# A change to a kernel

A Trainium2 kernel in raw Bass. Each change is traced through the code before it is run; then its result is given, and at the end why.

## The inputs

The reference program's inputs, by name, type and shape:

~~~text
x: float32 [64, 64, 256]
cond_256: float32 [64, 64]
L0_cond_norm_w: float32 [256, 64]
L0_cond_up_w: float32 [2048, 256]
L0_cond_down_w: float32 [256, 1024]
L1_cond_attn_gamma_w: float32 [256, 64]
L1_cond_attn_beta_w: float32 [256, 64]
L1_cond_W_q: float32 [256, 256]
L1_cond_W_k: float32 [256, 256]
L1_cond_W_v: float32 [256, 256]
L1_cond_W_o: float32 [256, 256]
L1_cond_attn_alpha_w: float32 [256, 64]
L1_cond_ffn_gamma_w: float32 [256, 64]
L1_cond_ffn_beta_w: float32 [256, 64]
L1_cond_gate_w: float32 [1024, 256]
L1_cond_hidden_w: float32 [1024, 256]
L1_cond_out_w: float32 [256, 1024]
L1_cond_out_b: float32 [256]
L1_cond_ffn_alpha_w: float32 [256, 64]
L2_cond_Wd: float32 [128, 256]
L2_cond_bd: float32 [128]
L2_cond_Wu: float32 [256, 128]
L2_cond_bu: float32 [256]
L2_cond_Wdd: float32 [32768, 64]
L2_cond_bdd: float32 [32768]
L2_cond_Wdu: float32 [32768, 64]
L2_cond_bdu: float32 [32768]
L3_cond_weight: float32 [256]
L3_cond_bias: float32 [256]
L3_cond_lin_w: float32 [256, 64]
L3_cond_lin_b: float32 [256]
~~~

## The kernel

This version passes the check below. Parts that the changes do not touch are left out, as marked.

~~~python
from contextlib import ExitStack
import concourse.bass as bass
from concourse import mybir
FP32 = mybir.dt.float32
FP32R = mybir.dt.float32r
BF16 = mybir.dt.bfloat16
ALU = mybir.AluOpType
ACT = mybir.ActivationFunctionType
AX = mybir.AxisListType
P = 128
B, L, D, C = 64, 64, 256, 64
T = B * L
DH = D // P
FF = 1024
FC = FF // P
HEADS, HD = 16, 16
BN = 128
# ... lines 18 to 28 left out
GT3, GB3 = 512, 512 // L
GEN_N = 2 * DH * BN
GEN_CALLS = P // 4
SLOT = GB3 * GEN_N
SPLITS = ((0, 0), (0, 1), (1, 0))
class Step:
    def __init__(self, t, k, n, turns=0):
        self.t, self.k, self.n, self.turns = t, k, n, turns
    def live(self, lag):
        return not isinstance(self.t, int) or 0 <= self.t - lag < self.n
    def first(self):
        return isinstance(self.t, int) and self.t == 0
    def last(self, lag):
        return isinstance(self.t, int) and self.t - lag == self.n - 1
    def first_tile(self, lag):
        return isinstance(self.t, int) and self.t == lag
    def at(self, lag):
        return self.t - lag if lag else self.t
    def turn(self, lag, ring):
        return (self.t - lag - self.slot(lag, ring)) // ring + 1
    def slot(self, lag, ring):
        return (self.k - lag) % ring
def pipeline(eng, n, lags, unroll, body, start=0, stop=None):
    first = max(unroll, lags + 1)
    turns = (n - first) // unroll
    for t in range(start, first):
        body(Step(t, t % unroll, n))
    if turns > 0:
        with eng.Fori(0, turns) as i:
            for k in range(first, first + unroll):
                body(Step(i * unroll + k, k % unroll, n, i))
    for t in range(first + max(turns, 0) * unroll, n + lags if stop is None else stop):
        body(Step(t, t % unroll, n))
def wait(eng, sem, count):
    if not isinstance(count, int) or count > 0:
        eng.wait_ge(sem, count)
def hold(eng, passed):
    eng.sem_inc(passed, 1)
def program(nc, io, out):
    with ExitStack() as ctx:
        def sb(name, shape, dt=FP32, c=ctx):
            return c.enter_context(nc.sbuf_tensor(name, shape, dt))
        bank = [ctx.enter_context(nc.psum_tensor(f"bank{i}", [P, 512], FP32)) for i in range(8)]
        core = dict(
# ... lines 73 to 75 left out
            ones=sb("ones", [P, P]),
            ident=sb("ident", [P, P]),
            ident_bf=sb("ident_bf", [P, P], BF16),
            vecs=sb("vecs", [P, 16]),
            rstd0=sb("rstd0", [P, T // P]),
            wscale=sb("wscale", [P, 4]),
# ... lines 82 to 85 left out
        core["mlp_sems"] = {n: ctx.enter_context(nc.semaphore("m_" + n)) for n in "xn_done h_done h_hi_done h_ready".split()}
# ... lines 87 to 95 left out
        adapter_w = nc.dram_tensor("adapter_w", [B, P * GEN_N], FP32, kind="Internal").ap()
        base_w = nc.dram_tensor("base_w", [2, P // 2 * GEN_N], FP32, kind="Internal").ap()
        slot_loaded = [ctx.enter_context(nc.semaphore(f"slot_loaded{i}")) for i in range(T // GT3)]
# ... lines 99 to 108 left out
V_OUTB, V_BD, V_BU, V_LNW, V_LNB, V_LINB, V_EVEN, V_ODD = 0, 2, 3, 5, 7, 9, 11, 12
def prologue(nc, io, core, bank, up, downq):
    NCH = 8
    CH = T // NCH
    UP = 2 * FF // 4
    x, cond, vecs, wscale = core["x"], core["cond"], core["vecs"], core["wscale"]
    with ExitStack() as c:
        def sb(name, shape, dt=FP32):
            return c.enter_context(nc.sbuf_tensor(name, shape, dt))
        def sem(name):
            return c.enter_context(nc.semaphore(name))
# ... lines 120 to 123 left out
        sq = core["stat"][:, 0:2 * DH * CH].rearrange("p (i h t) -> p i h t", i=2, h=DH)
        sq_sum = core["stat"][:, 2 * DH * CH:2 * (DH + 1) * CH].rearrange("p (i t) -> p i t", i=2)
# ... lines 126 to 135 left out
        def _(sp):
            sp.dma_start(cond_t[:], io["cond_t"]).then_inc(loaded_small, 16)
            sp.dma_start(cond_w[:], io["cond_w"]).then_inc(loaded_small, 16)
            sp.dma_start(vecs[:, 0:13], io["vecs"]).then_inc(loaded_small, 16)
# ... lines 140 to 147 left out
        def _(pool):
            nc.gpsimd.memset(core["ones"][:], 1.0).then_inc(pool_done, 1)
            for i in range(NCH):
# ... lines 151 to 153 left out
                nc.gpsimd.tensor_tensor(sq_sum[:, i % 2, :], sq[:, i % 2, 0, :], sq[:, i % 2, 1, :], ALU.add).then_inc(squares_summed, 1)
        @block.tensor
        def _(pe):
# ... lines 157 to 164 left out
            for i in range(NCH):
# ... lines 166 to 171 left out
                if i == 4:
                    pe.wait_ge(down_sum, 1)
                    nc.tensor.matmul(bank[3][:, 0:1], core["ones"][:], wscale[:, 0:1], start=True, stop=True).then_inc(down_total, 1)
        @block.scalar
        def _(act):
            for i in range(NCH):
# ... lines 178 to 180 left out
                nc.scalar.activation(sq[:, i % 2, :, :], x[:, :, i * CH:(i + 1) * CH], ACT.Square).then_inc(squares, 1)
# ... lines 182 to 184 left out
                if i == 3:
                    act.wait_ge(loaded_small, 64)
                    act.wait_ge(cond_ready, 1)
                    for h in range(DH):
                        nc.scalar.activation(cond[:, TAR, h, :], bank[1][:, (3 * DH + h) * B:(3 * DH + h + 1) * B], ACT.Tanh,
                                             bias=vecs[:, V_LINB + h:V_LINB + h + 1]).then_inc(act_step, 1)
# ... lines 191 to 193 left out
            nc.scalar.activation(core["rstd0"][:], bank[2][:, 0:T // P], ACT.Ln, scale=1.0 / D,
                                 bias=wscale[:, 3:4]).then_inc(act_step, 1)
            act.wait_ge(act_step, 3)
            nc.scalar.activation(core["rstd0"][:], core["rstd0"][:], ACT.Exp, scale=-0.5).then_inc(act_step, 1)
        @block.vector
        def _(ve):
# ... lines 200 to 221 left out
            nc.vector.tensor_reduce(wscale[:, 0:1], down_f[:], AX.X, ALU.add, apply_absolute_value=True).then_inc(down_sum, 1)
# ... lines 223 to 229 left out
def attention_rstd(nc, act, core, t):
    S = core["att_sems"]
    st = core["stat"][:, bass.ds(t * GT1, GT1)]
    nc.scalar.activation(st, st, ACT.Ln, scale=1.0 / D, bias=core["wscale"][:, 3:4]).then_inc(S["ln_done"], 1)
    act.wait_ge(S["ln_done"], t + 1)
    hold(act, S["passed"])
    nc.scalar.activation(st, st, ACT.Exp, scale=-0.5).then_inc(S["rstd_done"], 1)
def attention_input(nc, pool, core, t, k, part):
    x, cond, stat, h, S = core["x"], core["cond"], core["stat"], core["att_in"], core["att_sems"]
# ... lines 239 to 242 left out
    if part == 0:
        pool.wait_ge(S["rstd_done"], t + 1)
        wait(pool, S["h_ready"], t)
        nc.gpsimd.tensor_tensor(h[:], x[:, :, bass.ds(t * GT1, GT1)], stat[:, bass.ds(t * GT1, GT1)].unsqueeze(1).to_broadcast([P, DH, GT1]),
                                ALU.mult).then_inc(S["xn_done"], 1)
    elif part == 1:
        pool.wait_ge(S["xn_done"], 2 * t + 1)
        nc.gpsimd.tensor_tensor(hb, hb, of_batches(GAMMA1), ALU.mult).then_inc(S["xn_done"], 1)
        pool.wait_ge(S["xn_done"], 2 * t + 2)
        nc.gpsimd.tensor_tensor(hb, hb, of_batches(BETA1), ALU.add).then_inc(S["h_done"], 1)
    else:
        pool.wait_ge(S["h_hi_done"], t + 1)
        nc.gpsimd.tensor_tensor(lo, h[:], hi.bitcast(FP32), ALU.subtract).then_inc(S["h_ready"], 1)
def attention_input_high(nc, act, core, t, k):
    S = core["att_sems"]
    act.wait_ge(S["h_done"], t + 1)
    nc.scalar.activation(core["att_parts"][0][k], core["att_in"][:], ACT.Copy).then_inc(S["h_hi_done"], 1)
def layer0(nc, io, core, bank, up, downq):
    N = T // P
    BT = P // L
    x, cond, stat, wscale = core["x"], core["cond"], core["stat"], core["wscale"]
    WCH = W1 // N
    with ExitStack() as c:
        def sb(name, shape, dt=FP32):
            return c.enter_context(nc.sbuf_tensor(name, shape, dt))
        def sem(name):
            return c.enter_context(nc.semaphore(name))
# ... lines 270 to 277 left out
        sq, sq_sum = sb("sq0", [P, 2, DH, P]), sb("sq0_sum", [P, 2, P])
# ... lines 279 to 286 left out
        yt_ready, x_done, sq_done, ss_ready, ss_done = (sem("yt_ready"), sem("x_done"), sem("sq_done"),
# ... lines 288 to 290 left out
        passed, sq_sum_done = sem("passed"), sem("sq_sum_done")
        block = c.enter_context(nc.Block())
        @block.sync
        def _(sp):
            def body(s):
                wait(sp, w1_lo_done, s.at(3))
                sp.dma_start(stage[:, s.slot(0, 4), :], io["w1_t"][:, bass.ds(s.at(0) * WCH, WCH)]).then_inc(
# ... lines 298 to 300 left out
        def _(pool):
            def split_tile(s):
# ... lines 303 to 305 left out
                nc.gpsimd.tensor_tensor(xs[:, k].rearrange("p h (b l) -> p h b l", b=BT),
                                        x[:, :, bass.ds(t * P, P)].rearrange("p h (b l) -> p h b l", b=BT),
                                        cond[:, NORM, :, bass.ds(t * BT, BT)].unsqueeze(3).to_broadcast([P, DH, BT, L]),
                                        ALU.mult).then_inc(xs_done, 1)
# ... lines 310 to 314 left out
            def body(s):
# ... lines 316 to 322 left out
                if s.live(3):
                    k = s.slot(3, 2)
                    pool.wait_ge(sq_done, s.at(3) + 1)
                    wait(pool, ss_ready, s.at(4))
                    nc.gpsimd.tensor_tensor(sq_sum[:, k], sq[:, k, 0], sq[:, k, 1], ALU.add).then_inc(sq_sum_done, 1)
# ... lines 328 to 334 left out
        def _(pe):
# ... lines 336 to 348 left out
            def body(s):
# ... lines 350 to 360 left out
                if s.live(4):
                    pe.wait_ge(sq_sum_done, s.at(4) + 1)
                    wait(pe, ss_done, s.at(4))
                    nc.tensor.matmul(ss_ps, core["ones"][:], sq_sum[:, s.slot(4, 2), :], start=True, stop=True).then_inc(ss_ready, 1)
                if s.live(2):
                    pe.wait_ge(y_done, s.at(2) + 1)
                    wait(pe, x_done, s.at(2))
# ... lines 368 to 378 left out
        def _(act):
            nc.scalar.preload_act_table_set("gelu_and_others")
            def body(s):
# ... lines 382 to 385 left out
                if s.live(1):
                    act.wait_ge(small_step, 4 * s.at(1) + 4)
                    wait(act, q_done, s.at(2))
                    nc.scalar.activation(rounded[:, s.slot(1, 2)], h[:, s.slot(1, 2)], ACT.Copy, bias=ROUND,
                                         scale=small[:, s.slot(1, 4), 2:3]).then_inc(round_done, 1)
                if s.live(3):
                    act.wait_ge(x_done, s.at(3) + 1)
                    wait(act, sq_sum_done, s.at(4))
                    hold(act, passed)
                    nc.scalar.activation(sq[:, s.slot(3, 2)], x[:, :, bass.ds(s.at(3) * P, P)], ACT.Square).then_inc(sq_done, 1)
                for j in range(2):
                    if s.live(0):
# ... lines 398 to 400 left out
                        nc.scalar.activation(gelu[:, j, :], bank[2 * j + 1][:, :], ACT.Gelu,
                                             scale=core["rstd0"][:, bass.ds(s.at(0), 1)]).then_inc(gelu_done, 1)
                    if j == 0 and s.live(2):
                        act.wait_ge(y_ready, s.at(2) + 1)
                        wait(act, yt_ready, s.at(2))
                        nc.scalar.activation(y[:], y_ps, ACT.Copy,
                                             scale=small[:, s.slot(2, 4), 3:4]).then_inc(y_done, 1)
# ... lines 408 to 420 left out
        def _(ve):
            def body(s):
                if s.live(3):
                    t = s.at(3)
                    ve.wait_ge(yt_ready, t + 1)
                    xt = x[:, :, bass.ds(t * P, P)]
                    nc.vector.tensor_tensor(xt, xt, yt_ps, ALU.add).then_inc(x_done, 1)
# ... lines 428 to 431 left out
                if s.live(0):
                    t, k = s.at(0), s.slot(0, 2)
                    wait(ve, round_done, s.at(1))
                    for j in range(2):
                        ve.wait_ge(gelu_done, 2 * t + j + 1)
                        nc.vector.scalar_tensor_tensor(out=h[:, k, j * 512:(j + 1) * 512], in0=bank[2 * j][:, :],
                                                       scalar=core["rstd0"][:, bass.ds(t, 1)], in1=gelu[:, j, :],
                                                       op0=ALU.mult, op1=ALU.mult).then_inc(h_done, 1)
# ... lines 440 to 444 left out
                    nc.vector.tensor_scalar(m[:, 1:2], m[:, 0:1], 1e-5, 1.0 / 127.0, ALU.max, ALU.mult).then_inc(small_step, 1)
                    ve.wait_ge(small_step, 4 * t + 2)
                    nc.vector.reciprocal(m[:, 2:3], m[:, 1:2]).then_inc(small_step, 1)
                    nc.vector.tensor_scalar(m[:, 3:4], m[:, 0:1], 1e-5, wscale[:, 0:1], ALU.max, ALU.mult).then_inc(small_step, 1)
                if s.live(4):
                    ve.wait_ge(ss_ready, s.at(4) + 1)
                    nc.vector.tensor_copy(stat[:, bass.ds(s.at(4) * P, P)], ss_ps).then_inc(ss_done, 1)
            pipeline(ve, N, 4, 4, body)
def mlp_input(nc, pool, core, t, k, parts):
    x, cond, stat, h, S = core["x"], core["cond"], core["stat"], core["mlp_in"], core["mlp_sems"]
# ... lines 455 to 458 left out
    if 0 in parts:
        wait(pool, S["h_ready"], t)
        nc.gpsimd.tensor_tensor(h[:], x[:, :, bass.ds(t * GT3, GT3)], stat[:, bass.ds(t * GT3, GT3)].unsqueeze(1).to_broadcast([P, DH, GT3]),
                                ALU.mult).then_inc(S["xn_done"], 1)
    if 1 in parts:
        pool.wait_ge(S["xn_done"], 2 * t + 1)
        nc.gpsimd.tensor_tensor(hb, hb, of_batches(GAMMA2), ALU.mult).then_inc(S["xn_done"], 1)
    if 2 in parts:
        pool.wait_ge(S["xn_done"], 2 * t + 2)
        nc.gpsimd.tensor_tensor(hb, hb, of_batches(BETA2), ALU.add).then_inc(S["h_done"], 1)
    if 3 in parts:
        pool.wait_ge(S["h_hi_done"], t + 1)
        nc.gpsimd.tensor_tensor(lo[:], h[:], hi[:].bitcast(FP32), ALU.subtract).then_inc(S["h_ready"], 1)
def mlp_input_high(nc, act, core, t, k):
    S = core["mlp_sems"]
    act.wait_ge(S["h_done"], t + 1)
    nc.scalar.activation(core["mlp_parts"][0][k][:], core["mlp_in"][:], ACT.Copy).then_inc(S["h_hi_done"], 1)
def attention_to_end(nc, io, core, bank, keep, adapter_w, base_w, slot_loaded, out):
    GTA = GT1
# ... lines 478 to 481 left out
    GTS = GT3
    GBS = GTS // L
    NS = T // GTS
    LATE = 3
    x, cond, stat, vecs, wscale = core["x"], core["cond"], core["stat"], core["vecs"], core["wscale"]
    w1 = core["w1"]
    with ExitStack() as c:
        def sb(name, shape, dt=FP32, within=keep):
            return within.enter_context(nc.sbuf_tensor(name, shape, dt))
        def sem(name):
            return c.enter_context(nc.semaphore(name))
# ... lines 493 to 495 left out
        with ExitStack() as ca:
# ... lines 497 to 505 left out
            sq = sb("sq1", [P, DH, GTA], within=ca)
# ... lines 507 to 513 left out
        slots = weight_slots(core, own, gen_space)
# ... lines 515 to 524 left out
        S = {n: sem("m_" + n) for n in names} | core["mlp_sems"]
        hyper_loaded, base_copied, made_stored = ([sem(f"m_{n}{i}") for i in range(2)]
                                                  for n in ("hyper_loaded", "base_copied", "made_stored"))
        ending = adapter_and_norm(nc, core, bank, sb, sem, S, g, silu, ya, adapter_w, slots, slot_loaded, out)
# ... lines 529 to 533 left out
        def batches(ap):
            return ap.rearrange("p h (b l) -> p h b l", b=GBA)
# ... lines 536 to 543 left out
        def calls(s):
# ... lines 545 to 547 left out
            first, chunks = {0: (0, (5, 6, 7)), 1: (3, (0, 1, 3, 4, 5, 7)), 6: (29, (0, 2, 4)), 7: (32, ())}[t]
# ... lines 549 to 554 left out
        def _(sp):
# ... lines 556 to 561 left out
            def body(s):
                if s.live(0):
                    k = s.slot(0, 2)
                    wait(sp, S["gen_done"], s.at(1))
                    sp.dma_start(hyper[:, k].rearrange("p h n -> p (h n)"),
                                 io["gen_t"][:, bass.ds(s.at(0) * 2 * GEN_N, 2 * GEN_N)]).then_inc(hyper_loaded[k], 16)
                    wait(sp, made_stored[k], 32 * (s.turn(0, 2) - 1))
                    for half in range(2):
                        sp.dma_start(made[B * half:B * (half + 1), k].rearrange("p q n -> p (q n)"),
                                     base_w[half:half + 1, bass.ds(s.at(0) * 2 * GEN_N, 2 * GEN_N)].to_broadcast([B, 2 * GEN_N])).then_inc(
                                         base_copied[k], 16)
                if s.live(1):
                    k = s.slot(1, 2)
                    sp.wait_ge(S["gen_copied"], s.at(1) + 1)
# ... lines 576 to 581 left out
            for k in range(2):
                sp.wait_ge(made_stored[k], 32 * (GEN_CALLS // 2))
            for t in range(4):
                load_weights(sp, adapter_w, slots, slot_loaded, t)
            sp.wait_ge(S["xn_done"], 2 * NS)
# ... lines 587 to 589 left out
        def _(pool):
            def normalise(s, r):
                lag = lag_of(r)
                if s.live(lag):
# ... lines 594 to 596 left out
                    nc.gpsimd.tensor_tensor(pu, pu, rec[:, r % 2, :].unsqueeze(2).to_broadcast([P, 8, L]),
                                            ALU.mult).then_inc(A["norm_done"], 1)
            def residual(s):
                if s.live(4):
                    t = s.at(4)
                    xt = x[:, :, bass.ds(t * GTA, GTA)]
                    pool.wait_ge(A["ya_done"], t + 1)
                    hold(pool, A["passed"])
                    nc.gpsimd.tensor_tensor(xt, xt, ya1[:], ALU.add).then_inc(A["x_done"], 1)
            def attention_body(s):
# ... lines 607 to 618 left out
                if s.first_tile(2):
                    pool.wait_ge(A["base_loaded"], 32)
                    nc.gpsimd.tensor_scalar(delta_bias, delta_bias, 0.1, None, ALU.mult).then_inc(A["base_done"], 1)
                    pool.wait_ge(A["base_done"], 1)
                    nc.gpsimd.tensor_tensor(base, base, delta_bias, ALU.add).then_inc(A["base_done"], 1)
            def swiglu_body(s):
                if s.live(0):
                    t = s.at(0)
                    pool.wait_ge(A["x_done"], NA)
                    pool.wait_ge(A["ss_ln_done"], NA - LATE + 1 if s.last(0) else 2 * t + 2)
                    wait(pool, S["hidden_ready"], FC * s.at(1) if s.live(2) else 0)
                    hold(pool, S["passed"])
                    mlp_input(nc, pool, core, t, s.slot(0, 2), (0, 1, 2, 3))
            nc.gpsimd.memset(vs[:], 0.0).then_inc(A["v_cleared"], 1)
            pipeline(pool, NA, 5, 2, attention_body, stop=NA)
# ... lines 634 to 636 left out
            pool.wait_ge(A["x_done"], 2)
            pool.wait_ge(A["h_ready"], NA)
# ... lines 639 to 653 left out
            pipeline(pool, NS, 2, 2, swiglu_body, start=1)
            ending["gpsimd"](pool)
        @block.tensor
        def _(pe):
            def project(s, w, ps, out_ready):
                k = s.slot(1, 2)
                for m in range(2):
                    for n, (a, b) in enumerate(SPLITS):
                        for d in range(DH):
                            last = nc.tensor.matmul(ps[:, m * GTA:(m + 1) * GTA],
                                                    w1[a][:, w + d * D + m * P:w + d * D + (m + 1) * P], ha[b][k][:, d, :],
# ... lines 665 to 672 left out
            def keys(s):
                if s.live(1):
                    pe.wait_ge(A["h_ready"], s.at(1) + 1)
                    wait(pe, A["k_done"], s.at(2) + 1 if s.live(2) else 0)
                    project(s, W1_K, bank[0], "k_ready")
            def values(s):
# ... lines 679 to 682 left out
                for pair in range(2):
                    for n, (a, b) in enumerate(SPLITS):
                        for d in range(DH):
                            last = nc.tensor.matmul(bank[1][:, pair * D:(pair + 1) * D], ha[a][k][:, d, pair * P:(pair + 1) * P],
                                                    w1[b][:, W1_V + d * D:W1_V + (d + 1) * D],
                                                    start=n == d == 0, stop=n == 2 and d == DH - 1)
                last.then_inc(A["v_ready"], 1)
            def scores(s, two):
# ... lines 691 to 697 left out
                for pair in range(2):
                    for m in range(2):
                        at = (pair * 2 + m) * P
                        for member in range(2):
                            b = pair * 2 + member
                            for r in (2 * two, 2 * two + 1):
                                rows = slice(32 * r, 32 * r + 32)
                                last = nc.tensor.matmul(bank[2 + r % 2][L * member:L * (member + 1), at:at + P],
                                                        qs[rows, k, m, b * L:(b + 1) * L],
# ... lines 707 to 709 left out
            def transposes(s, r):
# ... lines 711 to 714 left out
                pe.wait_ge(A["norm_done"], u + 1)
# ... lines 716 to 719 left out
            def weighted_values(s):
# ... lines 721 to 727 left out
                for pair in range(2):
                    for m in range(2):
                        for member in range(2):
                            b = pair * 2 + member
                            for j in range(UNITS):
                                head = (m * 4 + j) * 32
                                last = nc.tensor.matmul(o_ps[32 * j:32 * j + 32, m, b * L:(b + 1) * L],
                                                        vs[:, k, b, head:head + 32],
                                                        pt[:, k, j, pair * 2 + m, member * L:(member + 1) * L],
                                                        start=True, stop=True)
                last.then_inc(A["pv_ready"], 1)
            def squares(t):
                pe.wait_ge(A["sq_done"], t + 1)
                pe.wait_ge(A["ya_done"], t + 1)
                for d in range(DH):
                    last = nc.tensor.matmul(bank[7][:, 0:GTA], core["ones"][:], sq[:, d, :], start=d == 0, stop=d == DH - 1)
                last.then_inc(A["ss_ready"], 1)
            def output(s):
                if s.live(4):
                    pe.wait_ge(A["ot_done"], s.at(4) + 1)
                    wait(pe, A["ss_done"], s.at(5) + 1 if s.live(5) else 0)
                    for m in range(DH):
                        for n, (a, b) in enumerate(SPLITS):
                            for d in range(2):
                                last = nc.tensor.matmul(bank[7][:, m * GTA:(m + 1) * GTA],
                                                        w1[a][:, W1_O + d * D + m * P:W1_O + d * D + (m + 1) * P], ot[b][:, d, :],
# ... lines 754 to 769 left out
            def hidden_chunk(s, f):
                if not s.live(1):
                    return
                k, u = s.slot(1, 2), s.at(1) * FC + f
                if f == 0:
                    pe.wait_ge(S["h_ready"], s.at(1) + 1)
                wait(pe, S["g_done"], u - 1 if s.live(2) or f >= 2 else 0)
# ... lines 777 to 783 left out
            def out_chunk(s, f, lag):
                if not s.live(lag):
                    return
                pe.wait_ge(S["g_ready"], s.at(lag) * FC + f + 1)
                if f == 0:
                    wait(pe, S["ya_done"], DH * s.at(lag))
                for m in range(DH):
                    for n, (a, b) in enumerate(SPLITS):
                        at = W1_OUT + f * D + m * P
                        last = nc.tensor.matmul(bank[5 + m][:, :], w1[a][:, at:at + P], gs[b][:, f % 2, :],
                                                start=f == n == 0, stop=f == FC - 1 and n == 2)
                last.then_inc(S["g_used"], 1)
            def generate(s, f):
                if not s.live(1) or f not in calls(s):
                    return
                turn, first = calls(s)[f]
                k = first % 2
# ... lines 801 to 804 left out
                pe.wait_ge(hyper_loaded[k], 16 * uses_before(turn, first) + 16)
                wait(pe, S["gen_copied"], call_number(turn, first))
# ... lines 807 to 813 left out
            def swiglu_body(s, start=0):
                for f in range(start, FC):
                    hidden_chunk(s, f)
                    generate(s, f)
                    out_chunk(s, (f - 1) % FC, 1 if f else 2)
            pipeline(pe, NA, 5, 2, attention_body, stop=NA + 1)
# ... lines 820 to 824 left out
            transposes(d1, 3)
            weighted_values(d1)
            scores(d1, 1)
            pe.wait_ge(A["k_done"], NA)
            pe.wait_ge(A["v_low_done"], NA)
            pe.wait_ge(A["v_high_done"], NA)
            hidden_chunk(s1, 0)
            transposes(d1, 0)
            transposes(d1, 1)
            squares(NA - 3)
            pe.wait_ge(A["sub_done"], NA * UNITS)
            hidden_chunk(s1, 1)
            transposes(d2, 2)
            transposes(d2, 3)
            output(d2)
            weighted_values(d2)
            hidden_chunk(s1, 2)
            pe.wait_ge(A["pt_done"], NA * UNITS)
            out_chunk(s1, 0, 1)
            squares(NA - 2)
            out_chunk(s1, 1, 1)
            hidden_chunk(s1, 3)
            output(d3)
            out_chunk(s1, 2, 1)
            hidden_chunk(s1, 4)
# ... lines 850 to 856 stand in the diff
            nc.scalar.preload_act_table_set("natural_log_exp_and_others")
            def exponentials(s, r):
                if s.live(2):
                    u = s.at(2) * UNITS + r
                    act.wait_ge(A["sub_done"], u + 1)
                    nc.scalar.activation(p[:, r, :], p[:, r, :], ACT.Exp, scale=SCALE).then_inc(A["exp_done"], 1)
            def take_transposed(s, r):
                lag = lag_of(r)
                if s.live(lag):
                    u = s.at(lag) * UNITS + r
                    act.wait_ge(A["pt_ready"], u + 1)
                    if r == 0:
                        wait(act, A["pv_ready"], s.at(lag) - 1)
                    nc.scalar.activation(pt[:, s.slot(lag, 2), r], bank[5 + r % 2][:, :].rearrange("p (n q) -> p n q", n=4),
                                         ACT.Copy).then_inc(A["pt_done"], 1)
            def rstd(s):
                if s.live(5):
                    st = stat[:, bass.ds(s.at(5) * GTA, GTA)]
                    act.wait_ge(A["ss_ready"], s.at(5) + 1)
                    hold(act, A["passed"])
                    nc.scalar.activation(st, bank[7][:, 0:GTA], ACT.Ln, scale=1.0 / D, bias=wscale[:, 3:4]).then_inc(A["ss_done"], 1)
                    act.wait_ge(A["ss_done"], s.at(5) + 1)
                    hold(act, A["passed"])
                    nc.scalar.activation(st, st, ACT.Exp, scale=-0.5).then_inc(A["ss_ln_done"], 1)
            def keep_squares(t):
                act.wait_ge(A["ss_ready"], t + 1)
                nc.scalar.activation(stat[:, t * GTA:(t + 1) * GTA], bank[7][:, 0:GTA], ACT.Copy).then_inc(A["ss_done"], 1)
            def late_rstd():
                st = stat[:, (NA - LATE) * GTA:T]
                nc.scalar.preload_act_table_set("natural_log_exp_and_others")
                act.wait_ge(A["ss_done"], NA)
                nc.scalar.activation(st, st, ACT.Ln, scale=1.0 / D, bias=wscale[:, 3:4]).then_inc(A["ss_done"], 1)
                act.wait_ge(A["ss_done"], NA + 1)
                nc.scalar.activation(st, st, ACT.Exp, scale=-0.5).then_inc(A["ss_ln_done"], 1)
# ... lines 891 to 897 left out
            def take_keys(s):
                if s.live(1):
                    act.wait_ge(A["k_ready"], s.at(1) + 1)
                    wait(act, A["s_ready"], UNITS * (s.at(1) - 1) if s.live(3) else 0)
                    for parity in range(2):
                        ins = nc.scalar.activation(ks[:, s.slot(1, 2)].rearrange("p c b e k -> p (c b) e k")[:, :, parity, :],
                                                   bank[0][:, :].rearrange("p (a k) -> p a k", k=L), ACT.Copy,
                                                   scale=vecs[:, V_EVEN + parity:V_EVEN + parity + 1])
# ... lines 906 to 915 left out
            def square(s):
                if s.live(4):
                    act.wait_ge(A["x_done"], s.at(4) + 1)
                    wait(act, A["ss_ready"], s.at(4))
                    hold(act, A["passed"])
                    nc.scalar.activation(sq[:], x[:, :, bass.ds(s.at(4) * GTA, GTA)], ACT.Square).then_inc(A["sq_done"], 1)
            def attention_body(s):
                rstd(s)
                if s.live(0) and not s.first():
# ... lines 925 to 930 left out
                if s.live(0) and not s.first():
# ... lines 932 to 941 left out
            def gate(s, f):
                u = s.at(1) * FC + f
                act.wait_ge(S["gate_ready"], u + 1)
                wait(act, S["g_done"], u - 1 if s.live(2) or f >= 2 else 0)
                nc.scalar.activation(silu[:, f % 2, :], bank[2 * (f % 2)][:, :], ACT.Silu).then_inc(S["silu_done"], 1)
            def gated_high(s, f):
                u = s.at(1) * FC + f
                act.wait_ge(S["g_done"], u + 1)
                wait(act, S["g_used"], u - 1 if s.live(2) or f >= 2 else 0)
                nc.scalar.activation(gs[0][:, f % 2, :], g[:, f % 2, :], ACT.Copy).then_inc(S["g_hi_done"], 1)
            def swiglu_body(s, start=0):
                for f in range(start, FC):
                    if s.live(1):
                        gate(s, f)
                        gated_high(s, f)
                    if f == 3 and s.live(0):
                        wait(act, S["hidden_ready"], FC * s.at(1) if s.live(2) else 0)
                        mlp_input_high(nc, act, core, s.at(0), s.slot(0, 2))
                    if f == 5 and s.first_tile(2):
                        late_rstd()
            act.wait_ge(A["v_cleared"], 1)
            pipeline(act, NA, 5, 2, attention_body, stop=NA + 1)
# ... lines 964 to 998 left out
            swiglu_body(s1, 5)
            pipeline(act, NS, 2, 2, swiglu_body, start=2)
            ending["scalar"](act)
        @block.vector
        def _(ve):
            def maxima(s, r):
                if s.live(2):
# ... lines 1006 to 1012 left out
                    nc.vector.tensor_tensor(p[:, r, :].rearrange("p (a k) -> p a k", a=8), sc,
                                            mx[:, r % 2, :].unsqueeze(2).to_broadcast([P, 8, L]),
                                            ALU.subtract).then_inc(A["sub_done"], 1)
            def sums(s, r):
                lag = lag_of(r)
                if s.live(lag):
# ... lines 1019 to 1021 left out
                    nc.vector.tensor_reduce(rsum[:, r % 2, :], p[:, r, :].rearrange("p (a k) -> p a k", a=8), AX.X,
                                            ALU.add).then_inc(A["sum_done"], 1)
                    ve.wait_ge(A["sum_done"], u + 1)
                    wait(ve, A["norm_done"], u - 1)
# ... lines 1026 to 1037 left out
            def scaled_output(s):
                if s.live(4):
                    t = s.at(4)
                    ve.wait_ge(A["o_ready"], t + 1)
                    wait(ve, A["x_done"], t)
                    nc.vector.tensor_tensor(batches(ya1[:]), batches(bank[7][:, :].rearrange("p (h t) -> p h t", h=DH)),
                                            of_batches(ALPHA1, t), ALU.mult).then_inc(A["ya_done"], 1)
# ... lines 1045 to 1056 left out
            def gated(s, f):
                u = s.at(1) * FC + f
# ... lines 1059 to 1061 left out
                nc.vector.tensor_tensor(g[:, f % 2, :], bank[2 * (f % 2) + 1][:, :], silu[:, f % 2, :],
                                        ALU.mult).then_inc(S["g_done"], 1)
# ... lines 1064 to 1066 left out
            def swiglu_body(s, start=0):
                for f in range(start, FC):
                    if f == 1 and s.live(2):
                        t = s.at(2)
                        ve.wait_ge(S["g_used"], FC * t + FC)
                        wait(ve, S["x_done"], t)
                        for m in range(DH):
                            nc.vector.scalar_tensor_tensor(out=ya[:, m, :].rearrange("p (b l) -> p b l", b=GBS),
                                                           in0=bank[5 + m][:, :].rearrange("p (b l) -> p b l", b=GBS),
                                                           scalar=vecs[:, V_OUTB + m:V_OUTB + m + 1],
                                                           in1=cond[:, ALPHA2, m, bass.ds(t * GBS, GBS)].unsqueeze(2).to_broadcast([P, GBS, L]),
                                                           op0=ALU.add, op1=ALU.mult).then_inc(S["ya_done"], 1)
                    if s.live(1):
                        gated(s, f)
                    if s.live(1) and f in calls(s):
                        turn, first = calls(s)[f]
                        k = first % 2
                        ve.wait_ge(S["gen_done"], call_number(turn, first) + 1)
                        ve.wait_ge(base_copied[k], 32 * uses_before(turn, first) + 32)
                        for chunk, ps in enumerate((bank[4], bank[7])):
                            ins = nc.vector.tensor_tensor(made[:, k, chunk, :], made[:, k, chunk, :], ps[:, :], ALU.add)
                        ins.then_inc(S["gen_copied"], 1)
                    if f == 3 and s.live(2):
                        t = s.at(2)
                        ve.wait_ge(S["ya_done"], 2 * t + 2)
                        xt = x[:, :, bass.ds(t * GTS, GTS)]
                        nc.vector.tensor_tensor(xt, xt, ya[:], ALU.add).then_inc(S["x_done"], 1)
            ve.wait_ge(A["v_cleared"], 1)
            pipeline(ve, NA, 5, 2, attention_body, stop=NA + 1)
            ve.wait_ge(S["cond_loaded"], 16)
            nc.vector.tensor_scalar(scaled[:], factors[:], 0.1, None, ALU.mult).then_inc(S["factors_ready"], 1)
            attention_body(d1)
            sums(d2, 2)
            output_low(d2)
            sums(d2, 3)
            gated(s1, 0)
            scaled_output(d2)
            gated(s1, 1)
            output_low(d3)
            gated(s1, 2)
            gated(s1, 3)
# ... lines 1108 to 1114 stand in the diff
        b = t * GB3 + part * GB3 // 2
# ... lines 1116 to 1122 stand in the diff
    sums = sb("sums", [P, 2, GT3])
    x_sum, sq_sum = sums[:, 0], sums[:, 1]
    gain, shift = sb("gain", [P, DH]), sb("shift", [P, DH, B])
    names = ("down_ready inner_done up_ready x_done x_sum_done mean_ready xc_done sq_done sq_sum_done var_ready ln_done rstd_done "
# ... lines 1127 to 1161 stand in the diff
                t = s.at(1)
# ... lines 1163 to 1220 stand in the diff
            lnb, lnw = (vecs[:, v + m:v + m + 1] for v in (V_LNB, V_LNW))
            nc.gpsimd.tensor_scalar(shift[:, m, :], cond[:, TAR, m, :], lnb, lnw, ALU.add, ALU.mult).then_inc(S["prep"], 1)
# ... lines 1223 to 1261 stand in the diff
        n, k = w.shape
        return w.T.reshape(k // P, P, n).transpose(1, 0, 2)
    def flat(w):
        return w.reshape(P, -1)
    def col(v):
        return v.reshape(-1, P).T
    x = np.asarray(a["x"]).reshape(T, D)
    g = {k: np.asarray(v) for k, v in a.items()}
    parity = (np.arange(P) // HD) % 2
    io = {
        "x_t": t_halves(x),
        "cond_t": g["cond_256"].T,
        "cond_w": np.concatenate([g[n].T for n in (
            "L0_cond_norm_w", "L1_cond_attn_gamma_w", "L1_cond_attn_beta_w", "L1_cond_attn_alpha_w",
            "L1_cond_ffn_gamma_w", "L1_cond_ffn_beta_w", "L1_cond_ffn_alpha_w", "L3_cond_lin_w")], axis=1),
        "vecs": np.concatenate([col(g["L1_cond_out_b"]), col(g["L2_cond_bd"]), col(g["L2_cond_bu"]),
                                col(g["L3_cond_weight"]), col(g["L3_cond_bias"]), col(g["L3_cond_lin_b"]),
                                np.stack([parity == 0, parity == 1], 1).astype(np.float32)], axis=1),
        "ident": np.eye(P, dtype=np.float32),
        "up_t": t_halves(g["L0_cond_up_w"]),
        "down_t": flat(t_halves(g["L0_cond_down_w"])),
        "w1_t": np.concatenate([flat(t_halves(g["L1_cond_" + n])) for n in (
            "W_q", "W_k", "W_v", "W_o", "gate_w", "hidden_w", "out_w")], axis=1),
    }
    def by_row(down, up, *trail):
        down, up = g["L2_cond_" + down].reshape((BN, DH, P) + trail), g["L2_cond_" + up].reshape((DH, P, BN) + trail)
        rest = tuple(range(3, 3 + len(trail)))
        return np.stack([down.transpose((2, 1, 0) + rest), up.transpose((2, 0, 1) + rest)], axis=1)
    delta = by_row("Wdd", "Wdu", C).reshape(2, GEN_CALLS, 2, GEN_N, C)
# ... lines 1291 to 1294 left out
def kernel(**inputs):
# ... lines 1296 to 1300 left out
    out = nc.dram_tensor("out", [P, DH, T], FP32, kind="ExternalOutput").ap()
# ... lines 1302 to 1304 left out
    return got.transpose(2, 1, 0).reshape(B, L, D)
~~~

## The check

Each version is built for the chip and then run in the instruction-level simulator with its race detector on. The run must end, and the outputs must be finite and agree with the reference within bounds. A version can fail by a data race, a semaphore race, a deadlock, NaN or inf, wrong values, a read of memory that it has not written, or a refusal by the build. The simulator fills memory that was never written with NaN and refuses most reads of bytes that still belong to an earlier tile. The race detector takes semaphore waits and drains, with what follows from them, as order. Queue order serves between TensorE's matmuls and transposes, except in the row-tile case below; on another engine it does not order a compute instruction's write after an earlier compute instruction's read, whatever the distance. It also counts as data races, when nothing orders them, two engines on one PSUM bank and 32-partition quadrant, reads included; two matmuls from different row tiles of one tiling mode into one bank and quadrant; and two Pool instructions in which different Q7 cores both read or both write the same 16 partitions, the cores being counted from each operand's start partition. A wait on an engine's compute instruction covers its earlier compute instructions. Most reads of SBUF or PSUM bytes last written under another tensor's name are refused, padding included.

## Change 1, to the kernel above

~~~diff
--- before.py
+++ after.py
@@ -850,7 +850,9 @@
             out_chunk(s1, 3, 1)
             squares(NA - 1)
             swiglu_body(s1, 5)
-            pipeline(pe, NS, 2, 2, swiglu_body, start=2)
+            pipeline(pe, NS, 2, 2, swiglu_body, start=2, stop=NS + 1)
+            ending["first_down"](pe)
+            swiglu_body(Step(NS + 1, 1, NS))
             ending["tensor"](pe)
         @block.scalar
         def _(act):
@@ -1108,7 +1110,9 @@
             scaled_output(d3)
             gated(s1, 4)
             swiglu_body(s1, 5)
-            pipeline(ve, NS, 2, 2, swiglu_body, start=2)
+            pipeline(ve, NS, 2, 2, swiglu_body, start=2, stop=NS + 1)
+            ending["first_relu"](ve)
+            swiglu_body(Step(NS + 1, 1, NS))
             ending["vector"](ve)
 def load_weights(sp, adapter_w, slots, slot_loaded, t):
     for part in range(2):
@@ -1116,7 +1120,9 @@
         sp.dma_start(slots[t][part].rearrange("p (b n) -> p b n", n=GEN_N),
                      adapter_w[b:b + GB3 // 2, :].rearrange("b (r n) -> r b n", r=P)).then_inc(slot_loaded[t], 16)
 def adapter_and_norm(nc, core, bank, sb, sem, swiglu, g, silu, ya, adapter_w, slots, slot_loaded, out):
-    N = T // GT3
+    TILES = T // GT3
+    PIECES = [(t, t * GT3, GT3) for t in range(TILES - 1)] + [(TILES - 1, T - GT3 + i * GT3 // 2, GT3 // 2) for i in range(2)]
+    N = len(PIECES)
     x, vecs, cond, wscale = core["x"], core["vecs"], core["cond"], core["wscale"]
     inner, log_var = core["mlp_in"][:, 0], core["mlp_in"][:, 1]
     xc, sq = (silu, g), ya
@@ -1127,35 +1133,61 @@
              "norm_done out_done stored prep").split()
     S = {n: sem("d_" + n) for n in names}
     down_ps, up_ps, mean_ps, var_ps, rstd_ps = bank[4], (bank[7], bank[0]), bank[1], bank[2], (bank[3], bank[5])
+    def piece(t, m):
+        _, at, width = PIECES[t]
+        return x[:, m, at:at + width]
+    def width(t):
+        return PIECES[t][2]
+    def batches(t):
+        _, at, w = PIECES[t]
+        return [(b, (b * L - at)) for b in range(at // L, (at + w) // L)]
+    def by_batch(ap, t):
+        return ap.rearrange("p (b l) -> p b l", l=L)
     def weight(t, b, which, half, col):
+        tile, b = PIECES[t][0], b % GB3
         at = (b % (GB3 // 2)) * GEN_N + (which * DH + half) * BN + 64 * col
-        return slots[t][b // (GB3 // 2)][:, at:at + 64]
+        return slots[tile][b // (GB3 // 2)][:, at:at + 64]
     def sync_program(sp):
-        for t in range(5, N):
+        for t in range(5, TILES):
             sp.wait_ge(S["down_ready"], 2 * t - 9)
             load_weights(sp, adapter_w, slots, slot_loaded, t)
     def scalar_program(act):
         nc.scalar.preload_act_table_set("natural_log_exp_and_others")
         def body(s):
             if s.live(2):
-                t, k = s.at(2), s.slot(2, 2)
+                t, k, w = s.at(2), s.at(2) % 2, width(s.at(2))
                 wait(act, S["sq_sum_done"], t)
                 for m in range(DH):
                     act.wait_ge(S["xc_done"], DH * t + m + 1)
-                    nc.scalar.activation(sq[:, m], xc[k][:, m], ACT.Square).then_inc(S["sq_done"], 1)
+                    nc.scalar.activation(sq[:, m, 0:w], xc[k][:, m, 0:w], ACT.Square).then_inc(S["sq_done"], 1)
                 act.wait_ge(S["var_ready"], t + 1)
                 wait(act, S["norm_done"], DH * (t - 1))
-                nc.scalar.activation(log_var, var_ps[:, :], ACT.Ln, scale=1.0 / D, bias=wscale[:, 2:3]).then_inc(S["ln_done"], 1)
+                nc.scalar.activation(log_var[:, 0:w], var_ps[:, 0:w], ACT.Ln, scale=1.0 / D, bias=wscale[:, 2:3]).then_inc(S["ln_done"], 1)
                 act.wait_ge(S["ln_done"], t + 1)
-                nc.scalar.activation(rstd_ps[k][:, :], log_var, ACT.Exp, scale=-0.5).then_inc(S["rstd_done"], 1)
+                nc.scalar.activation(rstd_ps[k][:, 0:w], log_var[:, 0:w], ACT.Exp, scale=-0.5).then_inc(S["rstd_done"], 1)
             if s.live(3):
+                t = s.at(3)
+                _, at, w = PIECES[t]
                 for m in range(DH):
-                    act.wait_ge(S["out_done"], DH * s.at(3) + m + 1)
-                    act.dma_start(out[:, m, bass.ds(s.at(3) * GT3, GT3)], x[:, m, bass.ds(s.at(3) * GT3, GT3)]).then_inc(S["stored"], 16)
-        act.wait_ge(swiglu["ya_done"], DH * N)
+                    act.wait_ge(S["out_done"], DH * t + m + 1)
+                    act.dma_start(out[:, m, at:at + w], piece(t, m)).then_inc(S["stored"], 16)
+        act.wait_ge(swiglu["ya_done"], DH * TILES)
         act.wait_ge(S["prep"], 6)
         pipeline(act, N, 3, N, body)
         act.wait_ge(S["stored"], 16 * DH * N)
+    def down(pe, t):
+        pe.wait_ge(slot_loaded[PIECES[t][0]], 32)
+        pe.wait_ge(swiglu["x_done"], PIECES[t][0] + 1)
+        wait(pe, S["inner_done"], t)
+        for b, at in batches(t):
+            for d in range(DH):
+                for col in range(2):
+                    last = nc.tensor.matmul(down_ps[64 * col:64 * col + 64, at:at + L], weight(t, b, 0, d, col),
+                                            x[:, d, b * L:(b + 1) * L], start=d == 0, stop=d == DH - 1)
+        last.then_inc(S["down_ready"], 1)
+    def first_down(pe):
+        pe.wait_ge(swiglu["gen_copied"], GEN_CALLS)
+        down(pe, 0)
     def tensor_program(pe):
         def body(s):
             if s.live(1):
@@ -1163,58 +1195,46 @@
                 pe.wait_ge(S["inner_done"], t + 1)
                 wait(pe, S["x_done"], DH * t)
                 for m in range(DH):
-                    for b in range(GB3):
+                    for b, at in batches(t):
                         for col in range(2):
-                            last = nc.tensor.matmul(up_ps[m][64 * col:64 * col + 64, b * L:(b + 1) * L], weight(t, b, 1, m, col),
-                                                    inner[:, b * L:(b + 1) * L], start=True, stop=True)
+                            last = nc.tensor.matmul(up_ps[m][64 * col:64 * col + 64, at:at + L], weight(t, b, 1, m, col),
+                                                    inner[:, at:at + L], start=True, stop=True)
                 last.then_inc(S["up_ready"], 1)
             if s.live(0):
-                t = s.at(0)
-                pe.wait_ge(slot_loaded[t], 32)
-                pe.wait_ge(swiglu["x_done"], t + 1)
-                wait(pe, S["inner_done"], t)
-                for b in range(GB3):
-                    at = t * GT3 + b * L
-                    for d in range(DH):
-                        for col in range(2):
-                            last = nc.tensor.matmul(down_ps[64 * col:64 * col + 64, b * L:(b + 1) * L], weight(t, b, 0, d, col),
-                                                    x[:, d, at:at + L], start=d == 0, stop=d == DH - 1)
-                last.then_inc(S["down_ready"], 1)
+                down(pe, s.at(0))
             if s.live(2):
-                t = s.at(2)
+                t, w = s.at(2), width(s.at(2))
                 pe.wait_ge(S["sq_sum_done"], t + 1)
                 wait(pe, S["ln_done"], t)
-                nc.tensor.matmul(var_ps[:, :], core["ones"][:], sq_sum, start=True, stop=True).then_inc(S["var_ready"], 1)
+                nc.tensor.matmul(var_ps[:, 0:w], core["ones"][:], sq_sum[:, 0:w], start=True, stop=True).then_inc(S["var_ready"], 1)
             if s.live(1):
-                t = s.at(1)
+                t, w = s.at(1), width(s.at(1))
                 pe.wait_ge(S["x_sum_done"], t + 1)
                 wait(pe, S["xc_done"], DH * t)
-                nc.tensor.matmul(mean_ps[:, :], core["ones"][:], x_sum, start=True, stop=True).then_inc(S["mean_ready"], 1)
-        pe.wait_ge(swiglu["gen_copied"], GEN_CALLS)
-        pe.wait_ge(swiglu["g_done"], N * FC)
-        pipeline(pe, N, 2, N, body)
+                nc.tensor.matmul(mean_ps[:, 0:w], core["ones"][:], x_sum[:, 0:w], start=True, stop=True).then_inc(S["mean_ready"], 1)
+        pe.wait_ge(swiglu["g_done"], TILES * FC)
+        pipeline(pe, N, 2, N, body, start=1)
     def gpsimd_program(pool):
         def body(s):
             if s.live(2):
-                t = s.at(2)
+                t, w = s.at(2), width(s.at(2))
                 pool.wait_ge(S["sq_done"], DH * (t + 1))
                 wait(pool, S["var_ready"], t)
-                nc.gpsimd.tensor_tensor(sq_sum, sq[:, 0, :], sq[:, 1, :], ALU.add).then_inc(S["sq_sum_done"], 1)
+                nc.gpsimd.tensor_tensor(sq_sum[:, 0:w], sq[:, 0, 0:w], sq[:, 1, 0:w], ALU.add).then_inc(S["sq_sum_done"], 1)
             if s.live(1):
-                t = s.at(1)
+                t, w = s.at(1), width(s.at(1))
                 pool.wait_ge(S["x_done"], DH * (t + 1))
                 wait(pool, S["mean_ready"], t)
-                nc.gpsimd.tensor_tensor(x_sum, x[:, 0, bass.ds(t * GT3, GT3)], x[:, 1, bass.ds(t * GT3, GT3)],
-                                        ALU.add).then_inc(S["x_sum_done"], 1)
+                nc.gpsimd.tensor_tensor(x_sum[:, 0:w], piece(t, 0), piece(t, 1), ALU.add).then_inc(S["x_sum_done"], 1)
             if s.live(3):
-                t, k = s.at(3), s.slot(3, 2)
+                t, k, w = s.at(3), s.at(3) % 2, width(s.at(3))
+                first, count = batches(t)[0][0], w // L
                 for m in range(DH):
                     pool.wait_ge(S["norm_done"], DH * t + m + 1)
-                    nc.gpsimd.tensor_tensor(x[:, m, bass.ds(t * GT3, GT3)].rearrange("p (b l) -> p b l", b=GB3),
-                                            xc[k][:, m, :].rearrange("p (b l) -> p b l", b=GB3),
-                                            shift[:, m, bass.ds(t * GB3, GB3)].unsqueeze(2).to_broadcast([P, GB3, L]),
+                    nc.gpsimd.tensor_tensor(by_batch(piece(t, m), t), by_batch(xc[k][:, m, 0:w], t),
+                                            shift[:, m, first:first + count].unsqueeze(2).to_broadcast([P, count, L]),
                                             ALU.add).then_inc(S["out_done"], 1)
-        pool.wait_ge(swiglu["g_used"], N * FC)
+        pool.wait_ge(swiglu["g_used"], TILES * FC)
         nc.gpsimd.memset(wscale[:, 2:3], LN_EPS).then_inc(S["prep"], 1)
         nc.gpsimd.tensor_tensor(gain[:], vecs[:, V_LNW:V_LNW + DH], vecs[:, V_LNW:V_LNW + DH], ALU.mult).then_inc(S["prep"], 1)
         for m in range(DH):
@@ -1223,39 +1243,42 @@
             pool.wait_ge(S["prep"], 3 + 2 * m)
             nc.gpsimd.tensor_scalar(shift[:, m, :], shift[:, m, :], lnb, None, ALU.add).then_inc(S["prep"], 1)
         pipeline(pool, N, 3, N, body)
+    def relu(ve, t):
+        w = width(t)
+        ve.wait_ge(S["down_ready"], t + 1)
+        wait(ve, S["up_ready"], t)
+        nc.vector.tensor_scalar(inner[:, 0:w], down_ps[:, 0:w], vecs[:, V_BD:V_BD + 1], 0.0, ALU.add,
+                                ALU.max).then_inc(S["inner_done"], 1)
+    def first_relu(ve):
+        ve.wait_ge(swiglu["h_ready"], TILES)
+        relu(ve, 0)
     def vector_program(ve):
         def body(s):
             if s.live(1):
-                t = s.at(1)
+                t, w = s.at(1), width(s.at(1))
                 for m in range(DH):
-                    xt = x[:, m, bass.ds(t * GT3, GT3)]
                     ve.wait_ge(S["up_ready"], t + 1)
-                    nc.vector.scalar_tensor_tensor(out=xt, in0=up_ps[m][:, :], scalar=vecs[:, V_BU + m:V_BU + m + 1],
-                                                   in1=xt, op0=ALU.add, op1=ALU.add).then_inc(S["x_done"], 1)
+                    nc.vector.scalar_tensor_tensor(out=piece(t, m), in0=up_ps[m][:, 0:w], scalar=vecs[:, V_BU + m:V_BU + m + 1],
+                                                   in1=piece(t, m), op0=ALU.add, op1=ALU.add).then_inc(S["x_done"], 1)
             if s.live(3):
-                t, k = s.at(3), s.slot(3, 2)
+                t, k, w = s.at(3), s.at(3) % 2, width(s.at(3))
                 ve.wait_ge(S["rstd_done"], t + 1)
                 for m in range(DH):
-                    nc.vector.scalar_tensor_tensor(out=xc[k][:, m, :], in0=xc[k][:, m, :], scalar=gain[:, m:m + 1],
-                                                   in1=rstd_ps[k][:, :], op0=ALU.mult, op1=ALU.mult).then_inc(S["norm_done"], 1)
+                    nc.vector.scalar_tensor_tensor(out=xc[k][:, m, 0:w], in0=xc[k][:, m, 0:w], scalar=gain[:, m:m + 1],
+                                                   in1=rstd_ps[k][:, 0:w], op0=ALU.mult, op1=ALU.mult).then_inc(S["norm_done"], 1)
             if s.live(0):
-                t = s.at(0)
-                ve.wait_ge(S["down_ready"], t + 1)
-                wait(ve, S["up_ready"], t)
-                nc.vector.tensor_scalar(inner, down_ps[:, :], vecs[:, V_BD:V_BD + 1], 0.0, ALU.add,
-                                        ALU.max).then_inc(S["inner_done"], 1)
+                relu(ve, s.at(0))
             if s.live(1):
-                t, k = s.at(1), s.slot(1, 2)
+                t, k, w = s.at(1), s.at(1) % 2, width(s.at(1))
                 ve.wait_ge(S["mean_ready"], t + 1)
                 wait(ve, S["out_done"], DH * (t - 1))
                 for m in range(DH):
-                    nc.vector.scalar_tensor_tensor(out=xc[k][:, m, :], in0=mean_ps[:, :], scalar=-1.0 / D,
-                                                   in1=x[:, m, bass.ds(t * GT3, GT3)], op0=ALU.mult,
-                                                   op1=ALU.add).then_inc(S["xc_done"], 1)
-        ve.wait_ge(swiglu["h_ready"], N)
+                    nc.vector.scalar_tensor_tensor(out=xc[k][:, m, 0:w], in0=mean_ps[:, 0:w], scalar=-1.0 / D,
+                                                   in1=piece(t, m), op0=ALU.mult, op1=ALU.add).then_inc(S["xc_done"], 1)
         ve.wait_ge(S["prep"], 6)
-        pipeline(ve, N, 3, N, body)
-    return dict(sync=sync_program, scalar=scalar_program, tensor=tensor_program, gpsimd=gpsimd_program, vector=vector_program)
+        pipeline(ve, N, 3, N, body, start=1)
+    return dict(sync=sync_program, scalar=scalar_program, tensor=tensor_program, gpsimd=gpsimd_program, vector=vector_program,
+                first_down=first_down, first_relu=first_relu)
 def layouts(a):
     import numpy as np
     def t_halves(w):
~~~

### Trace

1. The hunks, in order.
 - PE block: the swiglu pipeline stops at NS+1, then `ending["first_down"]`, then `swiglu_body(Step(NS + 1, 1, NS))`. Touches bank 4, x, slot 0, `down_ready`.
 - Vector block: the same with `first_relu`. Touches `inner`, bank 4, `inner_done`.
 - `adapter_and_norm` head: TILES = 8, PIECES has 9 entries, N = 9.
 - Helpers: `piece`, `width`, `batches`, `by_batch`, and `weight` indexed by tile.
 - SP: the loop runs to TILES.
 - ACT: widths w, ring index `at % 2`, 18 stores.
 - PE ending: `down` becomes a function, pipeline start=1.
 - Pool: widths and piece slices.
 - Vector ending: `relu` becomes a function, start=1, `h_ready` wait moved to `first_relu`.

2. Swiglu loops by hand. NS=8, lags 2, unroll 2: first=3, turns=(8-3)//2=2. Start=2 runs step 2, the Fori runs 3..6, and the tail is `range(7, 9)`, steps 7 and 8. Then comes Step(9, 1, 8). The old tail was 7, 8, 9 with k=9%2=1, so the step is identical. In step 9 live(0) and live(1) are false and live(2) is true with tile 7. On PE only `out_chunk(s, 7, 2)` remains. On Vector the ya pair and the x add for tile 7 remain. `calls(s)` is not reached there.

3. Does `first_down` use a free bank? `generate` fills banks 4 and 7, which Vector reads with `ps in (bank[4], bank[7])`. The last printed call entry with chunks is tile 6: first 29, chunks 0, 2, 4, so calls 29..31. The wait `gen_copied >= 32` holds until Vector has read them all, in its step 7. Gate and hidden use banks 0..3 and out uses 5 and 6. The open out accumulation of tile 7 sits in 5 and 6, and by the Trainium skill's PSUM page a start flag clears only its own bank and quadrants. Bank 4 closes.

4. Does `first_down` read finished data? It waits `slot_loaded[0] >= 32` (two DMAs of 16) and `swiglu["x_done"] >= 1`, the Vector add on tile 0. x columns 0..511 are written next by Vector's piece 0 add, after `up_ready >= 1`, which comes from a PE matmul behind `down(0)`. Closed both ways.

5. Can the early calls deadlock? PE after step 8 needs slot 0 (SP loads it after the `made_stored` waits), gen_copied 32 and x_done 1. None depends on Vector step 9. Vector then waits `h_ready >= 8` (Pool, tile 7, whose last subtract waits for ACT's `h_hi_done`) and `down_ready >= 1`. After that, PE's chunk 7 waits for g_ready 64, whose producer is in partly hidden `gated` code, called in step 8 of Vector or ACT. Vector step 9 waits `g_used >= 64`, supplied by that chunk. No cycle.

6. Is `inner` (mlp_in[:,0]) free at `first_relu`? Pool's last reader is the subtract that raises `h_ready` to 8, itself behind `h_hi_done >= 8`, so the ACT read is finished too. `relu(0)` then writes. `up(0)` waits `inner_done >= 1`. `down(1)` overwrites bank 4 only after `inner_done >= 1`. Closed.

7. SP: `wait_ge(S["down_ready"], 2 * t - 9)` for t=5, 6, 7 gives 1, 3, 5. Formerly `down_ready >= 1` implied every swiglu matmul was finished. Now it comes before PE's last `out_chunk`, which reads `w1[a][:, W1_OUT + 7*256 + m*128 ...]` and `gs`. Can slot 5's load overwrite those bytes? `weight_slots(core, own, gen_space)` is left out, so its placement is not printed.

8. Sizes narrow it. A slot is 4096 fp32 = 16 KiB per partition, in two parts of 8 KiB. Per split, w1 holds q, k, v, o of 512 columns each (8 KiB together), gate 8 KiB, hidden 8 KiB, out 8 KiB. Each group over w1[0] and w1[1] is exactly one slot. Slots 5, 6, 7 would fit gate, hidden, out in that order. The gate and hidden weights and `mlp_parts` have their last PE reads in step 8, before `down(0)`, so count 1 still covers them. The out weights would be slot 7 at count 5; `down(4)` stands behind the last chunk on PE. Only slot 5 in the out weights or `gs` would race. The printed lines neither show nor exclude that placement. This stays the main risk.

9. Slot reuse by count. `down_ready` increments once per piece. Count 3 implies up(1) finished, count 5 implies up(3), as before, since pieces 0..6 equal tiles 0..6. Slot 7 is read by pieces 7 and 8 and not reloaded.

10. Ending loops: n=9, unroll 9, first=9, turns=0. PE (lag 2, start 1) runs 1..10. Vector (lag 3, start 1) runs 1..11. ACT and Pool run 0..11. Skipped step 0 contained only `down(0)` and `relu(0)`, both already issued. With odd unroll, slot() at t=9 would give (0-2)%2=0 for piece 7, but the code uses `s.at(2) % 2` = 1 everywhere. Pieces 7 and 8 take rings 1 and 0 on ACT, Pool and Vector alike. Closed.

11. Pieces. Piece 7 is (7, 3584, 256), batches 56..59, offsets 0, 64, 128, 192. Piece 8 is (7, 3840, 256), batches 60..63, same offsets. `weight` reduces b%8 to 0..3 (part 0) and 4..7 (part 1). A middle piece 3: at 1536, b 24..31, b%8 0..7, offsets 0..448. Shift slices are 56:60 and 60:64, broadcast to [P,4,64], matching 256/64. Shapes agree. Nothing beyond 0:w is read.

12. Reuse waits with 9 pieces. `sq` is rewritten after `sq_sum_done >= t`. `sq_sum` after var_ready t, `x_sum` after mean_ready t. Mean bank after xc_done 2t, var bank after ln_done t. rstd bank after norm_done 2(t-1), which covers piece t-2. xc ring after out_done 2(t-1). For t=8: 14 norm increments cover pieces 0..6, so ring 0's piece 6 is finished. `log_var`: does Ln(t) pass Exp(t-1) on ACT? var_ready(t) comes through sq_sum_done from Square(t), whose completion covers the earlier Exp. Closed.

13. First writes over swiglu buffers. up(0) writes banks 7 and 0 after g_done 64, which covers the silu reads too. xc[0]=silu is written after mean_ready 1, behind PE's g_done wait. `ya` as sq is written after xc_done, behind Vector step 9's x add. Pool's `prep` starts after g_used 64. `relu(0)` reads only vecs, so moving the `prep >= 6` wait behind it is harmless; gain is first read later.

14. Stores: 18 DMAs raise `stored` to 288 = 16*2*9. Waits `ya_done >= 16`, `g_done >= 64` and `g_used >= 64` use TILES, so they keep the old counts. Operand types and engines are unchanged; Pool touches only SBUF.

15. Weighing. Every printed count, ring and bank closes. The riskiest new access is SP's early load of slot 5 at `down_ready >= 1` beside the last out chunk. If slot 5 lies in gate weights or parts, `down(0)`'s completion covers their reads; if in the out weights, a data race would come first. Nothing printed establishes that overlap, so a pass is the likelier forecast.

Verdict before the run: it passes the check (chance of passing: 69 in 100).

### Result

The version passed the check.

## Why change 1 passed

A near version failed with a data race:

~~~text
RaceCondition: Single-core race (core 0)
READ(g) without proper synchronization with prior op WRITE(g) which is DVE instruction #893, but this READ is only synchronized with DVE instructions through #892.
Prior Instruction I-7984 : DVE TensorScalarPtr wait:S[d_out_done]>=12 out=[dt.float32@g_set:[[1024, 128], [1, 256]]] in=[dt.float32@bank1_set:[[512, 128], [1, 256]], -0.00390625, dt.float32@x_sb_set+3584:[[8192, 128], [1, 256]]] op0=AluOpType.mult reverse0=False op1=AluOpType.add reverse1=False apply_transpose=False is_tensor_scalar_addr=False is_scalar_tensor_tensor=True is_tensor_tensor_scan=False negate_second_output=False  update:S[d_xc_done]++1
[cut]
~~~

From that version to this one:

~~~diff
--- before.py
+++ after.py
@@ -1156,5 +1156,5 @@
         def body(s):
             if s.live(2):
-                t, k, w = s.at(2), s.slot(2, 2), width(s.at(2))
+                t, k, w = s.at(2), s.at(2) % 2, width(s.at(2))
                 wait(act, S["sq_sum_done"], t)
                 for m in range(DH):
@@ -1228,5 +1228,5 @@
                 nc.gpsimd.tensor_tensor(x_sum[:, 0:w], piece(t, 0), piece(t, 1), ALU.add).then_inc(S["x_sum_done"], 1)
             if s.live(3):
-                t, k, w = s.at(3), s.slot(3, 2), width(s.at(3))
+                t, k, w = s.at(3), s.at(3) % 2, width(s.at(3))
                 first, count = batches(t)[0][0], w // L
                 for m in range(DH):
@@ -1262,5 +1262,5 @@
                                                    in1=piece(t, m), op0=ALU.add, op1=ALU.add).then_inc(S["x_done"], 1)
             if s.live(3):
-                t, k, w = s.at(3), s.slot(3, 2), width(s.at(3))
+                t, k, w = s.at(3), s.at(3) % 2, width(s.at(3))
                 ve.wait_ge(S["rstd_done"], t + 1)
                 for m in range(DH):
@@ -1270,5 +1270,5 @@
                 relu(ve, s.at(0))
             if s.live(1):
-                t, k, w = s.at(1), s.slot(1, 2), width(s.at(1))
+                t, k, w = s.at(1), s.at(1) % 2, width(s.at(1))
                 ve.wait_ge(S["mean_ready"], t + 1)
                 wait(ve, S["out_done"], DH * (t - 1))
~~~

The weakest place is the `xc` ring (`silu`, `g`). Nine pieces make the call `pipeline(..., N, 3, N, body)` unroll by 9, so `Step(t, t % unroll, n)` gives step 9 k=0, and `slot` computes `(self.k - lag) % ring`. For ring 2 that flips parity after step 8. The passing code takes `s.at(lag) % 2` from the piece itself.

The near version used `slot`. On Vector in step 8, piece 7 takes (8-1)%2 = 1 and writes `g`. This is the printed prior write: x offset 3584, width 256, `d_out_done>=12` = 2*(7-1). In step 9, piece 6 normalises with (0-3)%2 = 1, although its data were put in ring 0. It therefore reads `g` after the waits `up_ready >= 9` and `rstd_done >= 7`. The first reaches only back to `relu(8)`, the Vector instruction just before piece 7's first write, and the second follows piece 6's work; neither follows piece 7's write.

That Vector read is likely the cut reader, since the message does not name it. The message's rule is that a read must be synchronised with the prior write; the Trainium skill adds that the DRAIN after every VectorE op does not make a same-engine read after write safe. With the right ring, the `rstd_done` wait does cover the data read. The old even N kept k's parity equal to t's. Slot 5's placement is not printed; no race was reported there.

On a chip. No chip run of this version is shown, and a pass in the simulator leaves that open.

The trace in hindsight. The forecast was right. Step 10 decided it: it found that `slot()` breaks at step 9 with an odd unroll and that `s.at(2) % 2` gives pieces 7 and 8 rings 1 and 0. It did not follow piece 6, which the near version would have sent to ring 1 in step 9.

Step 13 is false in "`relu(0)` reads only vecs": the code also reads `down_ps[:, 0:w]`, bank 4, guarded by `down_ready`. Steps 7 and 8 rested on the left-out `weight_slots`. The pass settles their doubt for the simulator only: slot 5's load races with no late out-chunk read there. The passing version does not have that suspected fault under the checker.

To carry over. When a change alters the trip count of a pipeline that unrolls by its own length, recompute every ring index in the drain steps: an index taken from `t % unroll` keeps the parity of a two-slot ring only if the unroll is even.
